# A change to a kernel

A Trainium2 kernel in raw Bass. Each change is traced through the code before it is run; then its result is given, and at the end why.

## The inputs

From the reference program:

~~~python
kernel_name = 'mk_lm_tower_d1_tok_ids256_r4_e57e85'
~~~

The reference program's inputs, by name, type and shape:

~~~text
x: int32 [32, 128]
fside_BS_continuous_positions: float32 [32, 128]
L0_tok_emb: float32 [64, 64]
L0_tok_locality_shapes: float32 [64, 4]
L0_tok_w1: float32 [128, 64, 7]
L0_tok_b1: float32 [128]
L0_tok_w2: float32 [64, 128, 5]
L0_tok_b2: float32 [64]
L0_tok_w3: float32 [1, 64, 3]
L0_tok_b3: float32 [1]
L0_tok_multiscale_widths: float32 [4]
L0_tok_scale_weights: float32 [4]
L0_attn_Wq: float32 [64, 512]
L0_attn_bq: float32 [512]
L0_attn_Wk: float32 [64, 512]
L0_attn_bk: float32 [512]
L0_attn_Wv: float32 [64, 512]
L0_attn_bv: float32 [512]
L0_attn_Wo: float32 [512, 64]
L0_attn_bo: float32 [64]
L0_ffn_Wq_pk: float32 [64, 512]
L0_ffn_pk_keys: float32 [2, 64, 8, 32]
L0_ffn_Wq: float32 [64, 512]
L0_ffn_keys_table: float32 [32768, 64]
L0_ffn_values_table: float32 [32768, 64]
L0_ffn_Wo: float32 [512, 64]
~~~

## The kernel

This version passes the check below. Parts that the changes do not touch are left out, as marked.

~~~python
import math
from contextlib import ExitStack
import numpy as np
import concourse.bass as bass
from concourse import mybir
F32 = mybir.dt.float32
F16 = mybir.dt.float16
I32 = mybir.dt.int32
U32 = mybir.dt.uint32
ALU = mybir.AluOpType
ACT = mybir.ActivationFunctionType
AX_X = mybir.AxisListType.X
B, S, D = 32, 128, 64
VOCAB = 64
C1, C2 = 128, 64
K1, K2, K3 = 7, 5, 3
NSC = 4
H = 8
LAT = 512
NK, DK = 64, 32
TOP = 16
ROWS = NK * NK
HG = H - 1
TG = 128 // TOP
NT = S // TG
QB = 32 // TG
NG = 8
BLOCKS = NT // NG
NV = ROWS // 128
EARLY = ((), (0, 1, 2, 3), (4, 5), ())
LATE = (6, 7)
KVW = 2 * D
PHI = (1.0 + math.sqrt(5.0)) / 2.0
PHI_INV = float(np.float32(1.0 / PHI))
PHI_INT = 1618.0
TTT_SCALE = PHI_INT / 8.0
SIN_C = PHI * math.sqrt(2.0) * 51.85
COS_C = math.pi / PHI
ROUND = 12582912.0
TWO_PI = 6.283185
LN_EPS = 1e-5
LOWEST = -3.4e38
MASKED = -3.0e38
PAIRS_OF = [TOP // (a + 1) for a in range(TOP)]
NCAND = sum(PAIRS_OF)
NPICK = -(-NCAND // 4) * 4
HALF_ROWS = float(ROWS // 2)
LAST_RUNS = PAIRS_OF.index(1)
CONSTS = {}
# ... lines 50 to 55 left out
NCONST = _at
def score_slot(h):
    return 4 * (h % 2) + h // 2
def shape_constants():
    c = np.zeros((128, NCONST), np.float32)
    p = np.arange(128)
    def put(name, value):
        a, b = CONSTS[name]
        c[:, a:b] = value
# ... lines 65 to 71 left out
    put("rowno", np.where(own_token, np.tile(np.arange(NV), TG)[None, :], -1))
# ... lines 73 to 78 left out
def build(nc, d):
    ctx = ExitStack()
    with ctx:
        def sb(name, shape, dt=F32):
            return ctx.enter_context(nc.sbuf_tensor(name, shape, dt))
        def sem(name):
            return ctx.enter_context(nc.semaphore(name))
# ... lines 86 to 104 left out
        f_wpk = sb("f_wpk", [D, LAT])
        pkbd = sb("pkbd", [128, 4, 4 * NK])
        f_wo = sb("f_wo", [128, 4, D])
        last_table = sb("last_table", [128, NV, KVW])
        ones = sb("ones", [1, 128])
        def const(name, parts=128):
            a, b = CONSTS[name]
            return cst[0:parts, a:b]
        ident = const("ident")
        ids = sb("ids", [VOCAB, S], I32)
        pos = sb("pos", [128, S])
# ... lines 116 to 123 left out
        gates = col[:, 5:7]
        width = sb("width", [128, NSC])
        rwidth = sb("rwidth", [128, NSC])
        coef = sb("coef", [128, NSC])
        xd = sb("xd", [128, S])
        z = sb("z", [128, NSC, S])
        turn = sb("turn", [128, NSC, S])
        whole = sb("whole", [128, NSC, S])
        wave = sb("wave", [128, NSC, S])
        gauss = whole
        basis = sb("basis", [128, S])
        amps = sb("amps", [128, D])
# ... lines 136 to 149 left out
        wide_w = wide[:, :, :, :].rearrange("p a h s -> p (a h) s")
        hstat = sb("hstat", [128, 4, H])
        attn_t = sb("attn_t", [128, H, S])
# ... lines 153 to 157 left out
        cand2 = sb("cand2", [128, H, NCAND])
        cand_row = sb("cand_row", [128, H, NPICK], F16)
        best = sb("best", [128, H, TOP])
        best_no = sb("best_no", [128, H, TOP], U32)
        best_nof = sb("best_nof", [128, H, TOP])
        room = sb("room", [128, NT * (128 + TG * NV)])
        picks = (room[:, 0:H * TOP * NPICK // 2].bitcast(F16)
                 .rearrange("p (h r c) -> p h r c", h=H, r=TOP))
        spread_rows = room[:, 0:H * 64].bitcast(F16)
        spread_weight = room[:, H * 128:2 * H * 128]
        hot_q = room[:, 0:NT * 128].rearrange("p (g q) -> p g q", g=NT)
        hot_v = room[:, NT * 128:NT * (128 + TG * NV)].rearrange("p (g c) -> p g c", g=NT)
        row_no = sb("row_no", [128, H, TOP], F16)
        number16 = sb("number16", [128, NPICK], F16)
        blockof16 = sb("blockof16", [128, NT], F16)
        weight = sb("weight", [128, H, TOP])
        rows_t = sb("rows_t", [128, NT, H], U32)
        weight_t = sb("weight_t", [128, NT, H])
        rows_live = sb("rows_live", [128, 2, NT, HG], U32)
        wmask = sb("wmask", [128, NT * HG, 32])
        last_row = sb("last_row", [128, NT])
        last_q = sb("last_q", [128, NT])
        last_v = sb("last_v", [128, NT])
        xt2_1 = sb("xt2_1", [D, S])
        h2_1 = sb("h2_1", [128, D])
        xt2_2 = sb("xt2_2", [D, S])
        h2_2 = sb("h2_2", [128, D])
        gat = sb("gat", [128, NT * HG, KVW])
        kv = sb("kv", [128, H, KVW])
        f_kt = wide[0:D, 3, :, :]
        f_qt = big_c[0:D, :, :]
        f_a = big_a
        f_b = sb("f_b", [128, H, S])
        f_stat = sb("f_stat", [128, 4, H])
        f_t = attn_t
        f_ctx = sb("f_ctx", [128, 4, S])
        out_sb = sb("out_sb", [128, D])
        ps = [ctx.enter_context(nc.psum_tensor(f"bank{i}", [128, 512], F32)) for i in range(2)]
        ps_a, ps_b = ps
        ps_s = ctx.enter_context(nc.psum_tensor("scores", [128, H, S], F32))
        ps_t = ctx.enter_context(nc.psum_tensor("turned", [128, H, S], F32))
        ps_kv = ctx.enter_context(nc.psum_tensor("kvsum", [128, H, KVW], F32))
# ... lines 200 to 205 left out
        ps_out = ps_b[:, 384:384 + D]
        ps_no = ps_t[:, 4, :]
        ps_w = ps_t[:, 5, :]
        ps_last = ps_t[:, 6, :]
        ps_q = ps_s[:, 0:4, :]
        ps_k = ps_s[:, 4:8, :]
        ps_v = ps_t[:, 0:4, :].rearrange("p a b -> p (a b)")
        ps_ctx = ps_a[:, :].rearrange("p (c q) -> p c q", c=4)
        loaded = sem("loaded")
# ... lines 215 to 242 left out
        landed = [sem(f"landed{g}") for g in range(NG)]
        wmask_set, hot_set, sides_found = sem("wmask_set"), sem("hot_set"), sem("sides_found")
        filled, w_copied = sem("filled"), sem("w_copied")
        last_done, last_copied = sem("last_done"), sem("last_copied")
        group_used = [sem(f"group_used{g}") for g in range(NG)]
        kept = sem("kept")
        kv_copied = sem("kv_copied")
        fq_done, fq_copied, fk_done, fk_copied = (
# ... lines 251 to 257 left out
        class Steps:
            def __init__(self, eng, own):
                self.eng, self.own, self.n = eng, own, 0
            def finish(self):
                self.settle()
                self.eng.sem_clear(self.own)
                self.n = 0
            def step(self, ins):
                ins.then_inc(self.own, 1)
                self.n += 1
            def settle(self):
                self.eng.wait_ge(self.own, self.n)
            def link(self, ins):
                self.step(ins)
                self.settle()
        weight_loads = [
# ... lines 274 to 283 left out
            (wo[:, :, :], d["wo"].rearrange("(c p) n -> p c n", p=128)), (bo[:, :], d["bo"][:, :]),
            (f_wq[:, :], d["f_wq"][:, :]), (f_wpk[:, :], d["f_wpk"][:, :]),
            (f_wo[:, :, :], d["f_wo"].rearrange("(c p) n -> p c n", p=128)),
            (last_table[:, :, :], d["table"][HG * ROWS:H * ROWS, :].rearrange("(q v) n -> q v n", v=NV)),
        ]
        key_loads = [(pkbd[DK * (h % 4):DK * (h % 4 + 1), 2 * p + h // 4, NK * (h % 4):NK * (h % 4 + 1)],
                      d["pk"][p, h]) for p in range(2) for h in range(H)]
        N_FIRST = 12
        N_LOADS = 16 * (len(weight_loads) - N_FIRST + len(key_loads))
        def fill_bank(n):
            at = 4 * (n % 2)
            return ps_s[:, at:at + 4, :].rearrange("p a b -> p (a b)")
        block = ctx.enter_context(nc.Block())
        def b_is(b, n):
            return isinstance(b, int) and b == n
        def stages(b):
            return {"search": b < B, "field": b < B - 1, "combine": 1 <= b <= B, "rear": 2 <= b <= B + 1}
        FULL = {"search": True, "field": True, "combine": True, "rear": True}
        LOOP = (2, B - 1)
        def run_slots(eng, slot, loop_end=LOOP[1]):
            for b in range(LOOP[0]):
                slot(b, **stages(b))
            with eng.Fori(LOOP[0], loop_end) as b:
                slot(b, **FULL)
            for b in range(loop_end, B + 2):
                slot(b, **stages(b))
        @block.sync
        def _(sp):
            def load(b):
                sp.dma_start(ids[:, :], d["ids"][bass.ds(b * S, S)].partition_broadcast(VOCAB)).then_inc(ids_in, 16)
                sp.dma_start(pos[:, :], d["pos"][bass.ds(b * S, S)].partition_broadcast(128)).then_inc(pos_in, 16)
            def slot(b, search, field, combine, rear):
                if field and not b_is(b, B - 2):
                    sp.wait_ge(onehot_set, b + 2)
                    sp.wait_ge(z_set, b + 2)
                    load(b + 2)
                if rear:
                    sp.wait_ge(out_set, b - 1)
                    sp.dma_start(d["out"][bass.ds((b - 2) * S, S), :], out_sb[:, :]).then_inc(stored, 16)
            load(0)
            for dst, src in weight_loads[:N_FIRST:2]:
                sp.dma_start(dst, src).then_inc(loaded, 16)
            for dst, src in weight_loads[N_FIRST:]:
                sp.dma_start(dst, src).then_inc(loaded_all, 16)
            sp.wait_ge(ready, 1)
            for dst, src in key_loads:
                sp.dma_start(dst, src).then_inc(loaded_all, 16)
            sp.wait_ge(onehot_set, 1)
            sp.wait_ge(z_set, 1)
            load(1)
            run_slots(sp, slot, B - 2)
            sp.wait_ge(stored, 16 * (B + 1))
        @block.gpsimd
        def _(pool):
# ... lines 338 to 363 left out
        def _(act):
            own = Steps(act, act_step)
            A = nc.scalar.activation
            def gates_and_convolutions(b):
                act.wait_ge(conv1_sum, b + 1)
                A(conv1[:, K2 // 2:K2 // 2 + S], ps_conv1, ACT.Gelu, bias=b1[:, 0:1]).then_inc(conv1_act, 1)
                act.wait_ge(conv2_sum, b + 1)
                A(conv2[:, K3 // 2:K3 // 2 + S], ps_conv2, ACT.Gelu, bias=b2[:, 0:1]).then_inc(conv2_act, 1)
                act.wait_ge(conv3_sum, b + 1)
                A(ECTX, ps_conv3, ACT.Exp, scale=-1.0, bias=neg_b3[:, 0:1]).then_inc(gate_exp, 1)
            def wave_of(b):
                act.wait_ge(turn_set, b + 1)
                A(wave[:, :, :], turn[:, :, :], ACT.Sin, scale=TWO_PI).then_inc(wave_done, 1)
            def gauss_of(b):
                act.wait_ge(looked_up, b + 1)
                own.step(A(EAMP, looked[:, D + 2:D + 3], ACT.Exp, scale=-1.0))
                act.wait_ge(z_set, b + 1)
                own.link(A(gauss[:, :, :], z[:, :, :], ACT.Square))
                A(gauss[:, :, :], gauss[:, :, :], ACT.Exp, scale=-0.5).then_inc(gauss_done, 1)
            def deviation(b, n):
                act.wait_ge(var_set, 2 * b + n + 1)
                A(SD, VAR, ACT.Sqrt, scale=1.0 / D, bias=const("lneps")).then_inc(sd_done, 1)
            def keep_projections(b):
                act.wait_ge(qkv_done, b + 1)
                A(qt[:, :, :], ps_q, ACT.Copy).then_inc(q_copied, 1)
                A(kt[:, :, :], ps_k, ACT.Copy).then_inc(k_copied, 1)
                A(vt[:, :], ps_v, ACT.Copy).then_inc(v_copied, 1)
                act.wait_ge(scores_done, b + 1)
                A(big_a[:, :, :], ps_s[:, :, :], ACT.Abs, scale=TTT_SCALE).then_inc(abs_done, 1)
            def keep_sums(r):
                act.wait_ge(group_used[NG - 1], r + 1)
                A(kv[:, 0:HG, :], ps_kv[:, 0:HG, :], ACT.Copy).then_inc(kv_copied, 1)
            def keep_w(b):
                for n in range(NT // 2):
                    act.wait_ge(filled, NT // 2 * b + n + 1)
                    A(wide_w[:, :, n * 2 * TG:(n + 1) * 2 * TG].rearrange("p v t -> p t v"),
                      fill_bank(n).rearrange("p (t v) -> p t v", v=NV), ACT.Copy).then_inc(w_copied, 1)
            def keep_last(b):
                act.wait_ge(last_done, b + 1)
                A(kv[:, HG, :], ps_last, ACT.Copy).then_inc(last_copied, 1)
            def slot(b, search, field, combine, rear):
                r = b - 2
                if field:
                    gates_and_convolutions(b + 1)
                if search:
                    act.wait_ge(shifted, b + 1)
                    A(big_a[:, :, :], big_d[:, :, :], ACT.Exp).then_inc(exp_done, 1)
                if search:
# ... lines 412 to 415 left out
                    A(big_b[:, :, :], big_b[:, :, :], ACT.Sin, scale=TWO_PI).then_inc(damp_sin, 1)
                    A(big_d[:, :, :], big_a[:, :, :], ACT.Sin, scale=-COS_C, bias=const("halfpi")).then_inc(damp_cos, 1)
                if rear:
                    keep_sums(r)
                    act.wait_ge(fk_done, r + 1)
                    if search:
                        act.wait_ge(damp_turn, b + 1)
                    A(f_kt, ps_t[0:D, :, :], ACT.Copy).then_inc(fk_copied, 1)
                if search:
                    act.wait_ge(turned_done, b + 1)
                    A(attn_t[:, :, :], ps_t[:, :, :], ACT.Copy).then_inc(turned_copied, 1)
                    act.wait_ge(ctx_done, b + 1)
                    A(ctx_t[:, :, :], ps_ctx, ACT.Copy).then_inc(ctx_copied, 1)
                if field:
                    wave_of(b + 1)
                if search:
                    deviation(b, 1)
                    act.wait_ge(pkq_done, b + 1)
                    A(ctx_t[:, :, :], ps_ctx, ACT.Copy).then_inc(pkq_copied, 1)
                if rear:
                    act.wait_ge(fshifted, r + 1)
                    A(f_b[:, :, :], f_a[:, :, :], ACT.Exp).then_inc(fexp_done, 1)
                if field:
                    gauss_of(b + 1)
                if rear:
                    act.wait_ge(fturned_done, r + 1)
                    A(f_t[:, :, :], ps_t[:, :, :], ACT.Copy).then_inc(fturned_copied, 1)
                    act.wait_ge(fctx_done, r + 1)
                    A(f_ctx[:, :, :], ps_ctx, ACT.Copy).then_inc(fctx_copied, 1)
                if combine:
                    keep_w(b - 1)
                if field and not b_is(b, 0):
                    deviation(b + 1, 0)
                if search:
                    act.wait_ge(best_found, b + 1)
                    if combine:
                        act.wait_ge(filled, NT // 2 * b)
                    A(picks, best_nof[:, :, :].unsqueeze(3).to_broadcast([128, H, TOP, NPICK]),
                      ACT.Copy).then_inc(best_spread, 1)
                    act.wait_ge(best_shifted, b + 1)
                    A(weight[:, :, :], weight[:, :, :], ACT.Exp).then_inc(best_exp, 1)
                if combine:
                    keep_last(b - 1)
                if b_is(b, 0):
                    deviation(b + 1, 0)
                if field:
                    keep_projections(b + 1)
                if own.n:
                    own.finish()
            for dst, src in weight_loads[1:N_FIRST:2]:
                act.dma_start(dst, src).then_inc(loaded, 16)
# ... lines 467 to 470 left out
            gauss_of(0)
            deviation(0, 0)
            keep_projections(0)
            own.finish()
            run_slots(act, slot)
        @block.vector
        def _(dve):
            own = Steps(dve, dve_step)
            step, settle, link = own.step, own.settle, own.link
            V = nc.vector
            def over_keys(x):
                return x.unsqueeze(2).to_broadcast([128, H, S])
            def normalise(src, n, b):
                link(V.tensor_reduce(SUM, src, AX_X, ALU.add))
                link(V.tensor_scalar(MEAN, SUM, 1.0 / D, None, ALU.mult))
                link(V.tensor_scalar(xc[:, :], src, MEAN, None, ALU.subtract))
                link(V.tensor_tensor(sq[:, :], xc[:, :], xc[:, :], ALU.mult))
                V.tensor_reduce(VAR, sq[:, :], AX_X, ALU.add).then_inc(var_set, 1)
                dve.wait_ge(sd_done, 2 * b + n + 1)
                step(V.reciprocal(RS, SD))
                link(V.tensor_scalar(VAR, VAR, 1.0 / D, LN_EPS, ALU.mult, ALU.add))
                link(V.tensor_scalar(NEWT, RS, RS, VAR, ALU.mult, ALU.mult))
                link(V.tensor_scalar(NEWT, NEWT, -0.5, 1.5, ALU.mult, ALU.add))
                V.tensor_scalar(xn[:, 0:D], xc[:, :], RS, NEWT, ALU.mult, ALU.mult).then_inc(xn_set, 1)
# ... lines 495 to 508 left out
            def one_hot(b):
                dve.wait_ge(ids_in, 16 * (b + 1))
                V.tensor_scalar(onehot[:, K1 // 2:K1 // 2 + S], ids[:, :], const("vocab", VOCAB), None,
                                ALU.is_equal).then_inc(onehot_set, 1)
            def field_turns(b):
                dve.wait_ge(lookup_done, b + 1)
                V.tensor_copy(looked[:, :], ps_look).then_inc(looked_up, 1)
                dve.wait_ge(looked_up, b + 1)
                step(V.tensor_scalar(CENTER, looked[:, D:D + 1], 0.05, const("bytepos"), ALU.mult, ALU.add))
                link(V.scalar_tensor_tensor(ABSW, looked[:, D + 1:D + 2], -1.0, looked[:, D + 1:D + 2],
                                            ALU.mult, ALU.max))
                step(V.tensor_scalar(width[:, :], scale_width[:, :], ABSW, 1e-5, ALU.mult, ALU.add))
                step(V.tensor_scalar(PHASE, looked[:, D + 3:D + 4], 0.5, 0.25, ALU.mult, ALU.add))
                settle()
                step(V.reciprocal(rwidth[:, :], width[:, :]))
                dve.wait_ge(pos_in, 16 * (b + 1))
                step(V.tensor_scalar(xd[:, :], pos[:, :], CENTER, None, ALU.subtract))
                settle()
                for s in range(NSC):
                    step(V.tensor_scalar(turn[:, s, :], xd[:, :], rwidth[:, s:s + 1], 16.0, ALU.mult, ALU.min))
                settle()
                V.tensor_scalar(z[:, :, :], turn[:, :, :], -16.0, None, ALU.max).then_inc(z_set, 1)
                dve.wait_ge(z_set, b + 1)
                link(V.tensor_scalar(turn[:, :, :], z[:, :, :], PHASE, None, ALU.add))
                link(V.tensor_scalar(whole[:, :, :], turn[:, :, :], ROUND, -ROUND, ALU.add, ALU.add))
                V.tensor_tensor(turn[:, :, :], turn[:, :, :], whole[:, :, :], ALU.subtract).then_inc(turn_set, 1)
            def field_basis(b):
                dve.wait_ge(gate_exp, b + 1)
                dve.wait_ge(gauss_done, b + 1)
                link(V.tensor_scalar(gates, gates_e, 1.0, None, ALU.add))
                link(V.reciprocal(gates, gates))
                step(V.tensor_scalar(coef[:, :], scale_w2[:, :], AMP, None, ALU.mult))
                step(V.tensor_scalar(amps[:, :], looked[:, 0:D], CTX, None, ALU.mult))
                dve.wait_ge(wave_done, b + 1)
                link(V.tensor_tensor(wave[:, :, :], wave[:, :, :], gauss[:, :, :], ALU.mult))
                link(V.tensor_scalar(basis[:, :], wave[:, 0, :], coef[:, 0:1], None, ALU.mult))
                for s in range(1, NSC):
                    ins = V.scalar_tensor_tensor(basis[:, :], wave[:, s, :], coef[:, s:s + 1], basis[:, :],
                                                 ALU.mult, ALU.add)
                    if s < NSC - 1:
                        link(ins)
                ins.then_inc(amps_set, 1)
            def first_norm(b):
                dve.wait_ge(field_done, b + 1)
                link(V.tensor_copy(h1[:, :], ps_field))
                normalise(h1[:, :], 0, b)
                dve.wait_ge(xt_done, 2 * b + 1)
                V.tensor_copy(xt[0:D, :], ps_xt[0:D, :]).then_inc(xt_copied, 1)
            def floors(b):
                dve.wait_ge(abs_done, b + 1)
                link(V.tensor_copy(big_i[:, :, :], big_a[:, :, :]))
                link(V.tensor_tensor(big_b[:, :, :], big_i[:, :, :], big_a[:, :, :], ALU.is_gt))
                link(V.tensor_tensor(big_c[:, :, :], big_i[:, :, :], big_b[:, :, :], ALU.subtract))
# ... lines 562 to 589 left out
            def second_norm(b):
                dve.wait_ge(out_done, b + 1)
                link(V.tensor_tensor(h2[:, :], h1[:, :], ps_out, ALU.add))
                normalise(h2[:, :], 1, b)
                dve.wait_ge(xt_done, 2 * b + 2)
                V.tensor_copy(xt2[:, :], ps_xt[0:D, :]).then_inc(xt_copied, 1)
# ... lines 596 to 604 left out
            def best_pairs(b):
                step(V.tensor_copy(top_nof[:, 0:H, :], top_no[:, 0:H, :]))
                step(V.tensor_scalar(top_nof[:, H:2 * H, :], top_no[:, H:2 * H, :], float(NK), -HALF_ROWS,
                                     ALU.mult, ALU.add))
                settle()
                for src, dst in ((top, cand), (top_nof, cand_row)):
                    at = 0
                    for a in range(LAST_RUNS):
                        n = PAIRS_OF[a]
                        step(V.tensor_tensor(dst[:, :, at:at + n], src[:, H:2 * H, 0:n],
                                             src[:, 0:H, a:a + 1].to_broadcast([128, H, n]), ALU.add))
                        at += n
                    n = TOP - LAST_RUNS
                    step(V.tensor_tensor(dst[:, :, at:at + n], src[:, 0:H, LAST_RUNS:TOP],
                                         src[:, H:2 * H, 0:1].to_broadcast([128, H, n]), ALU.add))
                settle()
                best16(range(H), cand, cand2, best, best_no)
                V.tensor_copy(best_nof[:, :, :], best_no[:, :, :]).then_inc(best_found, 1)
                V.tensor_tensor(weight[:, :, :], best[:, :, :], best[:, :, 0:1].to_broadcast([128, H, TOP]),
                                ALU.subtract).then_inc(best_shifted, 1)
            def spread(src, dst):
                return V.tensor_tensor(dst.rearrange("p (h t r) -> p h t r", h=H, t=TG),
                                       src[:, :, :].unsqueeze(2).to_broadcast([128, H, TG, TOP]),
                                       const("placeof").unsqueeze(1).unsqueeze(3).to_broadcast([128, H, TG, TOP]),
                                       ALU.mult)
            def row_numbers(b):
                flat = picks.rearrange("p h r c -> p (h r) c")
                dve.wait_ge(best_spread, b + 1)
                link(V.tensor_tensor(flat, flat, number16[:, :].unsqueeze(1).to_broadcast([128, H * TOP, NPICK]),
                                     ALU.is_equal))
                link(V.tensor_tensor(picks, picks, cand_row[:, :, :].unsqueeze(2).to_broadcast([128, H, TOP, NPICK]),
                                     ALU.mult))
                for n in (NPICK // 2, NPICK // 4):
                    link(V.tensor_tensor(flat[:, :, 0:n], flat[:, :, 0:n], flat[:, :, n:2 * n], ALU.add))
                with nc.allow_low_precision("a sum of one number and zeros"):
                    link(V.tensor_reduce(row_no[:, :, :].rearrange("p h r -> p (h r)"), flat[:, :, 0:NPICK // 4],
                                         AX_X, ALU.add))
                spread(row_no, spread_rows).then_inc(rows_spread, 1)
                dve.wait_ge(best_exp, b + 1)
                link(V.tensor_reduce(hstat[:, 0, :], weight[:, :, :], AX_X, ALU.add))
                link(V.reciprocal(hstat[:, 1, :], hstat[:, 0, :]))
                link(V.tensor_tensor(weight[:, :, :], weight[:, :, :],
                                     hstat[:, 1, :].unsqueeze(2).to_broadcast([128, H, TOP]), ALU.mult))
                spread(weight, spread_weight).then_inc(picks_set, 1)
            def hand_over(b):
                dve.wait_ge(picks_turned, b + 1)
                if not b_is(b, 0):
                    dve.wait_ge(rows_taken, b)
                step(V.tensor_copy(weight_t[:, :, :], ps_w.rearrange("p (h g) -> p g h", h=H)))
                V.tensor_scalar(rows_t[:, :, :], ps_no.rearrange("p (h g) -> p g h", h=H), HALF_ROWS, None,
                                ALU.add).then_inc(rows_ready, 1)
# ... lines 656 to 668 left out
                ins.then_inc(wmask_set, 1)
            def last_factors(b):
                dve.wait_ge(rows_ready, b + 1)
                link(V.tensor_copy(last_row[:, :], rows_t[:, :, HG]))
                link(V.tensor_scalar(last_q[:, :], last_row[:, :], 1.0 / NV, -0.5 + 0.5 / NV, ALU.mult, ALU.add))
                link(V.tensor_scalar(last_q[:, :], last_q[:, :], ROUND, -ROUND, ALU.add, ALU.add))
                link(V.scalar_tensor_tensor(last_v[:, :], last_q[:, :], -float(NV), last_row[:, :],
                                            ALU.mult, ALU.add))
            def hot_factors(blocks):
                for g in blocks:
                    step(V.tensor_scalar(hot_q[:, g, :], const("number"), last_q[:, g:g + 1],
                                         weight_t[:, g, HG:H], ALU.is_equal, ALU.mult))
                    step(V.tensor_scalar(hot_v[:, g, :], const("rowno"), last_v[:, g:g + 1], None,
                                         ALU.is_equal))
            def slot(b, search, field, combine, rear):
                r = b - 2
                if field:
                    one_hot(b + 1)
                if rear:
# ... lines 688 to 690 left out
                if combine:
                    step(V.tensor_copy(h2_1[:, :], h2[:, :]))
                    step(V.tensor_copy(xt2_1[:, :], xt2[:, :]))
                if rear or combine:
                    settle()
                    dve.sem_inc(kept, 1)
                if search and rear:
                    dve.wait_ge(last_done, b - 1)
                if search:
                    floors(b)
                if rear and combine:
                    hand_over(b - 1)
                if search:
                    lattice_weights(b)
                if search:
# ... lines 706 to 708 left out
                if rear:
                    dve.wait_ge(fq_done, r + 1)
                    V.tensor_scalar(f_qt[:, :, :], ps_s[0:D, :, :], 0.125, None, ALU.mult).then_inc(fq_copied, 1)
                if field:
                    field_turns(b + 1)
                if combine:
                    last_factors(b - 1)
                    hot_factors(range(NT // 2))
                if search:
                    second_norm(b)
                if rear:
                    dve.wait_ge(fsim_done, r + 1)
                    V.tensor_tensor(f_b[:, :, :], ps_s[:, :, :],
                                    const("causal").unsqueeze(1).to_broadcast([128, H, S]),
                                    ALU.add).then_inc(fsim_used, 1)
                    dve.wait_ge(fsim_used, r + 1)
                    link(V.tensor_reduce(f_stat[:, 0, :], f_b[:, :, :], AX_X, ALU.max))
                    V.tensor_tensor(f_a[:, :, :], f_b[:, :, :], over_keys(f_stat[:, 0, :]),
                                    ALU.subtract).then_inc(fshifted, 1)
                if combine:
                    hot_factors(range(NT // 2, NT))
                    settle()
                    dve.sem_inc(hot_set, 1)
                if search:
                    best_of_sides(b)
                if rear:
                    dve.wait_ge(fexp_done, r + 1)
                    link(V.tensor_reduce(f_stat[:, 1, :], f_b[:, :, :], AX_X, ALU.add))
                    link(V.reciprocal(f_stat[:, 2, :], f_stat[:, 1, :]))
                    V.tensor_tensor(f_a[:, :, :], f_b[:, :, :], over_keys(f_stat[:, 2, :]),
                                    ALU.mult).then_inc(fprob_set, 1)
                if field:
                    field_basis(b + 1)
                if search:
                    best_pairs(b)
                if field and not b_is(b, 0):
                    first_norm(b + 1)
                if search:
                    row_numbers(b)
                if b_is(b, 0):
                    hand_over(b)
                    first_norm(b + 1)
                if rear:
                    dve.wait_ge(fout_done, r + 1)
                    dve.wait_ge(stored, 16 * (r + 1))
                    V.tensor_tensor(out_sb[:, :], h2_2[:, :], ps_out, ALU.add).then_inc(out_set, 1)
                    settle()
                    dve.wait_ge(out_set, r + 1)
                own.finish()
# ... lines 758 to 768 left out
            step(V.tensor_copy(number16[:, :], const("number")[:, 0:NPICK]))
            step(V.tensor_copy(blockof16[:, :], const("blockof")))
            V.tensor_scalar(neg_b3[:, :], b3[:, :], -1.0, None, ALU.mult).then_inc(ready, 1)
            settle()
            one_hot(0)
            field_turns(0)
            field_basis(0)
            first_norm(0)
            own.finish()
            run_slots(dve, slot)
        @block.tensor
        def _(pe):
            mm = nc.tensor.matmul
            turn_ = nc.tensor.transpose
            def fixed_wait_first():
                pe.wait_ge(ready, 2)
            def convolve(b):
# ... lines 786 to 799 left out
            def field_product(b):
                pe.wait_ge(amps_set, b + 1)
                mm(ps_field, basis[:, :], amps[:, :], start=True, stop=True).then_inc(field_done, 1)
            def turn_first_norm(b):
                pe.wait_ge(xn_set, 2 * b + 1)
                turn_(ps_xt, xn[:, :], ident).then_inc(xt_done, 1)
            def projections(b):
                pe.wait_ge(xt_copied, 2 * b + 1)
                for c in range(4):
                    mm(ps_q[:, c, :], wq[:, 128 * c:128 * (c + 1)], xt[:, :], start=True, stop=True)
                    mm(ps_k[:, c, :], wk[:, 128 * c:128 * (c + 1)], xt[:, :], start=True, stop=True)
                mm(ps_v, xt[:, :], wv[:, :], start=True, stop=True).then_inc(qkv_done, 1)
            def scores(b):
                pe.wait_ge(q_copied, b + 1)
                pe.wait_ge(k_copied, b + 1)
                for h in range(H):
                    at = D * (h % 2)
                    ins = mm(ps_s[:, score_slot(h), :], qt[at:at + D, h // 2, :], kt[at:at + D, h // 2, :],
                             start=True, stop=True)
                ins.then_inc(scores_done, 1)
            def sum_rows(b, groups):
                for g in groups:
                    pe.wait_ge(landed[g], 16 * BLOCKS * HG * (b + 1))
                    for block in range(g * BLOCKS, (g + 1) * BLOCKS):
                        at = block // QB * 32
                        for h in range(HG):
                            n = block * HG + h
                            ins = mm(ps_kv[at:at + 32, h, :], wmask[:, n, :], gat[:, n, :],
                                     start=(block % QB == 0 and h % 4 == 0),
                                     stop=(block % QB == QB - 1 and h in (3, HG - 1)))
                    ins.then_inc(group_used[g], 1)
            def fill_w(b):
                pe.wait_ge(hot_set, b + 1)
                for n in range(NT // 2):
                    fixed_wait_first()
                    if n >= 2:
                        pe.wait_ge(w_copied, NT // 2 * b + n - 1)
                    for g in (2 * n, 2 * n + 1):
                        at = g % 2 * TG * NV
                        ins = mm(fill_bank(n)[:, at:at + TG * NV], hot_q[:, g, :], hot_v[:, g, :],
                                 start=True, stop=True)
                    ins.then_inc(filled, 1)
            def multiply_last(b):
                fixed_wait_first()
                pe.wait_ge(w_copied, NT // 2 * (b + 1))
                for v in range(NV):
                    ins = mm(ps_last, wide_w[:, v, :], last_table[:, v, :], start=(v == 0), stop=(v == NV - 1))
                ins.then_inc(last_done, 1)
            def turn_picks(b):
                fixed_wait_first()
                if not b_is(b, 0):
                    pe.wait_ge(last_copied, b)
                for src, dst, block_of, is_set in (
                        (spread_rows, ps_no, blockof16[:, :], rows_spread),
                        (spread_weight, ps_w, const("blockof"), picks_set)):
                    pe.wait_ge(is_set, b + 1)
                    for h in range(H):
                        ins = mm(dst[:, h * NT:(h + 1) * NT], src[:, h * 128:(h + 1) * 128],
                                 block_of, start=True, stop=True)
                ins.then_inc(picks_turned, 1)
            def turn_keys(r, free, n):
                pe.wait_ge(free, n)
                pe.wait_ge(kv_copied, r + 1)
                for h in range(H):
                    ins = turn_(ps_t[:, h, :], kv[:, h, :], ident)
                ins.then_inc(fk_done, 1)
            def table_queries(r):
                pe.wait_ge(kept, r + 2)
                for h in range(H):
                    ins = mm(ps_s[0:D, h, :], f_wq[:, D * h:D * (h + 1)], xt2_2[:, :], start=True, stop=True)
                ins.then_inc(fq_done, 1)
            def slot(b, search, field, combine, rear):
# ... lines 872 to 874 left out
                if rear and not search:
                    fixed_wait_first()
                    table_queries(r)
                    sum_rows(r, LATE)
                    turn_keys(r, rows_ready, B)
                elif rear:
                    sum_rows(r, LATE)
                    turn_keys(r, v_copied, b + 1)
                    fixed_wait_first()
                    pe.wait_ge(scores_used, b + 1)
                    table_queries(r)
                if rear:
                    pe.wait_ge(fk_copied, r + 1)
                if search:
# ... lines 889 to 902 left out
                    for c in range(4):
                        mm(ps_out, ctx_t[:, c, :], wo[:, c, :], start=(c == 0), stop=False)
                    mm(ps_out, ones[:, :], bo[:, :], start=False, stop=True).then_inc(out_done, 1)
                if rear:
                    pe.wait_ge(fq_copied, r + 1)
# ... lines 908 to 941 left out
                if combine:
                    if search:
                        pe.wait_ge(sides_found, b + 1)
                    if rear:
                        pe.wait_ge(fsim_used, r + 1)
                    fill_w(b - 1)
                if field:
                    field_product(b + 1)
                if combine:
                    multiply_last(b - 1)
                if b_is(b, 0):
                    turn_picks(b)
                if field:
                    turn_first_norm(b + 1)
                    fixed_wait_first()
                    pe.wait_ge(sims_copied, b + 1)
                    projections(b + 1)
                if combine:
                    sum_rows(b - 1, EARLY[2])
                if field:
                    scores(b + 1)
                if rear:
                    pe.wait_ge(fctx_copied, r + 1)
                    for c in range(4):
                        ins = mm(ps_out, f_ctx[:, c, :], f_wo[:, c, :], start=(c == 0), stop=(c == 3))
                    ins.then_inc(fout_done, 1)
                if combine:
# ... lines 969 to 980 left out
def kernel(**inputs):
# ... lines 982 to 1010 left out
    for name, value in layout.items():
        value = np.ascontiguousarray(value)
        arrays[f"in_{name}"] = value
        d[name] = nc.dram_tensor(f"in_{name}", value.shape, mybir.dt.from_np(value.dtype), kind="ExternalInput").ap()
    d["out"] = nc.dram_tensor("out", (B * S, D), F32, kind="ExternalOutput").ap()
# ... lines 1016 to 1019 left out
~~~

## The check

Each version is built for the chip and then run in the instruction-level simulator with its race detector on. The run must end, and the outputs must be finite and agree with the reference within bounds. A version can fail by a data race, a semaphore race, a deadlock, NaN or inf, wrong values, a read of memory that it has not written, or a refusal by the build. The simulator fills memory that was never written with NaN and refuses most reads of bytes that still belong to an earlier tile.

## Change 1, to the kernel above

~~~diff
--- before.py
+++ after.py
@@ -20,13 +20,17 @@
 NK, DK = 64, 32
 TOP = 16
 ROWS = NK * NK
-HG = H - 1
+HM = 2
+HG = H - HM
 TG = 128 // TOP
 NT = S // TG
 QB = 32 // TG
 NG = 8
 BLOCKS = NT // NG
 NV = ROWS // 128
+PV = 4
+PARTS = NV // PV
+PBUF = 4
 EARLY = ((), (0, 1, 2, 3), (4, 5), ())
 LATE = (6, 7)
 KVW = 2 * D
@@ -105,7 +109,7 @@
         f_wpk = sb("f_wpk", [D, LAT])
         pkbd = sb("pkbd", [128, 4, 4 * NK])
         f_wo = sb("f_wo", [128, 4, D])
-        last_table = sb("last_table", [128, NV, KVW])
+        last_table = sb("last_table", [128, PBUF, PV, KVW])
         ones = sb("ones", [1, 128])
         def const(name, parts=128):
             a, b = CONSTS[name]
@@ -129,7 +133,7 @@
         z = sb("z", [128, NSC, S])
         turn = sb("turn", [128, NSC, S])
         whole = sb("whole", [128, NSC, S])
-        wave = sb("wave", [128, NSC, S])
+        wave = turn
         gauss = whole
         basis = sb("basis", [128, S])
         amps = sb("amps", [128, D])
@@ -161,10 +165,11 @@
         best_no = sb("best_no", [128, H, TOP], U32)
         best_nof = sb("best_nof", [128, H, TOP])
         room = sb("room", [128, NT * (128 + TG * NV)])
-        picks = (room[:, 0:H * TOP * NPICK // 2].bitcast(F16)
+        picks_room = sb("picks_room", [128, H * TOP * NPICK // 2])
+        picks = (picks_room[:, :].bitcast(F16)
                  .rearrange("p (h r c) -> p h r c", h=H, r=TOP))
-        spread_rows = room[:, 0:H * 64].bitcast(F16)
-        spread_weight = room[:, H * 128:2 * H * 128]
+        spread_rows = picks_room[:, 0:H * 64].bitcast(F16)
+        spread_weight = picks_room[:, H * 128:2 * H * 128]
         hot_q = room[:, 0:NT * 128].rearrange("p (g q) -> p g q", g=NT)
         hot_v = room[:, NT * 128:NT * (128 + TG * NV)].rearrange("p (g c) -> p g c", g=NT)
         row_no = sb("row_no", [128, H, TOP], F16)
@@ -175,9 +180,9 @@
         weight_t = sb("weight_t", [128, NT, H])
         rows_live = sb("rows_live", [128, 2, NT, HG], U32)
         wmask = sb("wmask", [128, NT * HG, 32])
-        last_row = sb("last_row", [128, NT])
-        last_q = sb("last_q", [128, NT])
-        last_v = sb("last_v", [128, NT])
+        last_row = sb("last_row", [128, NT, HM])
+        last_q = sb("last_q", [128, NT, HM])
+        last_v = sb("last_v", [128, NT, HM])
         xt2_1 = sb("xt2_1", [D, S])
         h2_1 = sb("h2_1", [128, D])
         xt2_2 = sb("xt2_2", [D, S])
@@ -187,7 +192,7 @@
         f_kt = wide[0:D, 3, :, :]
         f_qt = big_c[0:D, :, :]
         f_a = big_a
-        f_b = sb("f_b", [128, H, S])
+        f_b = attn_t
         f_stat = sb("f_stat", [128, 4, H])
         f_t = attn_t
         f_ctx = sb("f_ctx", [128, 4, S])
@@ -206,7 +211,7 @@
         ps_out = ps_b[:, 384:384 + D]
         ps_no = ps_t[:, 4, :]
         ps_w = ps_t[:, 5, :]
-        ps_last = ps_t[:, 6, :]
+        ps_last = ps_t[:, 6:6 + HM, :]
         ps_q = ps_s[:, 0:4, :]
         ps_k = ps_s[:, 4:8, :]
         ps_v = ps_t[:, 0:4, :].rearrange("p a b -> p (a b)")
@@ -244,6 +249,7 @@
         wmask_set, hot_set, sides_found = sem("wmask_set"), sem("hot_set"), sem("sides_found")
         filled, w_copied = sem("filled"), sem("w_copied")
         last_done, last_copied = sem("last_done"), sem("last_copied")
+        table_in, table_used = sem("table_in"), sem("table_used")
         group_used = [sem(f"group_used{g}") for g in range(NG)]
         kept = sem("kept")
         kv_copied = sem("kv_copied")
@@ -284,7 +290,6 @@
             (wo[:, :, :], d["wo"].rearrange("(c p) n -> p c n", p=128)), (bo[:, :], d["bo"][:, :]),
             (f_wq[:, :], d["f_wq"][:, :]), (f_wpk[:, :], d["f_wpk"][:, :]),
             (f_wo[:, :, :], d["f_wo"].rearrange("(c p) n -> p c n", p=128)),
-            (last_table[:, :, :], d["table"][HG * ROWS:H * ROWS, :].rearrange("(q v) n -> q v n", v=NV)),
         ]
         key_loads = [(pkbd[DK * (h % 4):DK * (h % 4 + 1), 2 * p + h // 4, NK * (h % 4):NK * (h % 4 + 1)],
                       d["pk"][p, h]) for p in range(2) for h in range(H)]
@@ -312,11 +317,22 @@
             def load(b):
                 sp.dma_start(ids[:, :], d["ids"][bass.ds(b * S, S)].partition_broadcast(VOCAB)).then_inc(ids_in, 16)
                 sp.dma_start(pos[:, :], d["pos"][bass.ds(b * S, S)].partition_broadcast(128)).then_inc(pos_in, 16)
+            def load_part(n):
+                head, part = divmod(n, PARTS)
+                table = d["table"][(HG + head) * ROWS:(HG + head + 1) * ROWS, :]
+                sp.dma_start(last_table[:, n % PBUF, :, :],
+                             table.rearrange("(q v) n -> q v n", v=NV)[:, part * PV:(part + 1) * PV, :]
+                             ).then_inc(table_in, 16)
             def slot(b, search, field, combine, rear):
                 if field and not b_is(b, B - 2):
                     sp.wait_ge(onehot_set, b + 2)
                     sp.wait_ge(z_set, b + 2)
                     load(b + 2)
+                if combine:
+                    for part in range(HM * PARTS):
+                        if part >= PBUF or not b_is(b, 1):
+                            sp.wait_ge(table_used, HM * PARTS * (b - 1) + part - PBUF + 1)
+                        load_part(part)
                 if rear:
                     sp.wait_ge(out_set, b - 1)
                     sp.dma_start(d["out"][bass.ds((b - 2) * S, S), :], out_sb[:, :]).then_inc(stored, 16)
@@ -388,19 +404,22 @@
                 A(qt[:, :, :], ps_q, ACT.Copy).then_inc(q_copied, 1)
                 A(kt[:, :, :], ps_k, ACT.Copy).then_inc(k_copied, 1)
                 A(vt[:, :], ps_v, ACT.Copy).then_inc(v_copied, 1)
+            def keep_scores(b):
                 act.wait_ge(scores_done, b + 1)
                 A(big_a[:, :, :], ps_s[:, :, :], ACT.Abs, scale=TTT_SCALE).then_inc(abs_done, 1)
             def keep_sums(r):
                 act.wait_ge(group_used[NG - 1], r + 1)
                 A(kv[:, 0:HG, :], ps_kv[:, 0:HG, :], ACT.Copy).then_inc(kv_copied, 1)
-            def keep_w(b):
+            def keep_w(b, m):
+                if m > 0:
+                    act.wait_ge(last_done, HM * b + m)
                 for n in range(NT // 2):
-                    act.wait_ge(filled, NT // 2 * b + n + 1)
+                    act.wait_ge(filled, NT // 2 * (HM * b + m) + n + 1)
                     A(wide_w[:, :, n * 2 * TG:(n + 1) * 2 * TG].rearrange("p v t -> p t v"),
                       fill_bank(n).rearrange("p (t v) -> p t v", v=NV), ACT.Copy).then_inc(w_copied, 1)
             def keep_last(b):
-                act.wait_ge(last_done, b + 1)
-                A(kv[:, HG, :], ps_last, ACT.Copy).then_inc(last_copied, 1)
+                act.wait_ge(last_done, HM * (b + 1))
+                A(kv[:, HG:H, :], ps_last, ACT.Copy).then_inc(last_copied, 1)
             def slot(b, search, field, combine, rear):
                 r = b - 2
                 if field:
@@ -443,23 +462,25 @@
                     act.wait_ge(fctx_done, r + 1)
                     A(f_ctx[:, :, :], ps_ctx, ACT.Copy).then_inc(fctx_copied, 1)
                 if combine:
-                    keep_w(b - 1)
+                    keep_w(b - 1, 0)
                 if field and not b_is(b, 0):
                     deviation(b + 1, 0)
                 if search:
                     act.wait_ge(best_found, b + 1)
-                    if combine:
-                        act.wait_ge(filled, NT // 2 * b)
                     A(picks, best_nof[:, :, :].unsqueeze(3).to_broadcast([128, H, TOP, NPICK]),
                       ACT.Copy).then_inc(best_spread, 1)
                     act.wait_ge(best_shifted, b + 1)
                     A(weight[:, :, :], weight[:, :, :], ACT.Exp).then_inc(best_exp, 1)
                 if combine:
-                    keep_last(b - 1)
+                    keep_w(b - 1, 1)
                 if b_is(b, 0):
                     deviation(b + 1, 0)
                 if field:
                     keep_projections(b + 1)
+                if combine:
+                    keep_last(b - 1)
+                if field:
+                    keep_scores(b + 1)
                 if own.n:
                     own.finish()
             for dst, src in weight_loads[1:N_FIRST:2]:
@@ -471,6 +492,7 @@
             gauss_of(0)
             deviation(0, 0)
             keep_projections(0)
+            keep_scores(0)
             own.finish()
             run_slots(act, slot)
         @block.vector
@@ -552,6 +574,7 @@
                 dve.wait_ge(field_done, b + 1)
                 link(V.tensor_copy(h1[:, :], ps_field))
                 normalise(h1[:, :], 0, b)
+            def keep_xt(b):
                 dve.wait_ge(xt_done, 2 * b + 1)
                 V.tensor_copy(xt[0:D, :], ps_xt[0:D, :]).then_inc(xt_copied, 1)
             def floors(b):
@@ -627,13 +650,15 @@
                                        src[:, :, :].unsqueeze(2).to_broadcast([128, H, TG, TOP]),
                                        const("placeof").unsqueeze(1).unsqueeze(3).to_broadcast([128, H, TG, TOP]),
                                        ALU.mult)
-            def row_numbers(b):
+            def pick_rows(b):
                 flat = picks.rearrange("p h r c -> p (h r) c")
                 dve.wait_ge(best_spread, b + 1)
                 link(V.tensor_tensor(flat, flat, number16[:, :].unsqueeze(1).to_broadcast([128, H * TOP, NPICK]),
                                      ALU.is_equal))
                 link(V.tensor_tensor(picks, picks, cand_row[:, :, :].unsqueeze(2).to_broadcast([128, H, TOP, NPICK]),
                                      ALU.mult))
+            def row_numbers(b):
+                flat = picks.rearrange("p h r c -> p (h r) c")
                 for n in (NPICK // 2, NPICK // 4):
                     link(V.tensor_tensor(flat[:, :, 0:n], flat[:, :, 0:n], flat[:, :, n:2 * n], ALU.add))
                 with nc.allow_low_precision("a sum of one number and zeros"):
@@ -669,16 +694,16 @@
                 ins.then_inc(wmask_set, 1)
             def last_factors(b):
                 dve.wait_ge(rows_ready, b + 1)
-                link(V.tensor_copy(last_row[:, :], rows_t[:, :, HG]))
-                link(V.tensor_scalar(last_q[:, :], last_row[:, :], 1.0 / NV, -0.5 + 0.5 / NV, ALU.mult, ALU.add))
-                link(V.tensor_scalar(last_q[:, :], last_q[:, :], ROUND, -ROUND, ALU.add, ALU.add))
-                link(V.scalar_tensor_tensor(last_v[:, :], last_q[:, :], -float(NV), last_row[:, :],
+                link(V.tensor_copy(last_row[:, :, :], rows_t[:, :, HG:H]))
+                link(V.tensor_scalar(last_q[:, :, :], last_row[:, :, :], 1.0 / NV, -0.5 + 0.5 / NV, ALU.mult, ALU.add))
+                link(V.tensor_scalar(last_q[:, :, :], last_q[:, :, :], ROUND, -ROUND, ALU.add, ALU.add))
+                link(V.scalar_tensor_tensor(last_v[:, :, :], last_q[:, :, :], -float(NV), last_row[:, :, :],
                                             ALU.mult, ALU.add))
-            def hot_factors(blocks):
+            def hot_factors(m, blocks):
                 for g in blocks:
-                    step(V.tensor_scalar(hot_q[:, g, :], const("number"), last_q[:, g:g + 1],
-                                         weight_t[:, g, HG:H], ALU.is_equal, ALU.mult))
-                    step(V.tensor_scalar(hot_v[:, g, :], const("rowno"), last_v[:, g:g + 1], None,
+                    step(V.tensor_scalar(hot_q[:, g, :], const("number"), last_q[:, g, m:m + 1],
+                                         weight_t[:, g, HG + m:HG + m + 1], ALU.is_equal, ALU.mult))
+                    step(V.tensor_scalar(hot_v[:, g, :], const("rowno"), last_v[:, g, m:m + 1], None,
                                          ALU.is_equal))
             def slot(b, search, field, combine, rear):
                 r = b - 2
@@ -695,7 +720,7 @@
                     settle()
                     dve.sem_inc(kept, 1)
                 if search and rear:
-                    dve.wait_ge(last_done, b - 1)
+                    dve.wait_ge(last_done, HM * (b - 1))
                 if search:
                     floors(b)
                 if rear and combine:
@@ -713,7 +738,7 @@
                     field_turns(b + 1)
                 if combine:
                     last_factors(b - 1)
-                    hot_factors(range(NT // 2))
+                    hot_factors(0, range(NT // 2))
                 if search:
                     second_norm(b)
                 if rear:
@@ -726,7 +751,7 @@
                     V.tensor_tensor(f_a[:, :, :], f_b[:, :, :], over_keys(f_stat[:, 0, :]),
                                     ALU.subtract).then_inc(fshifted, 1)
                 if combine:
-                    hot_factors(range(NT // 2, NT))
+                    hot_factors(0, range(NT // 2, NT))
                     settle()
                     dve.sem_inc(hot_set, 1)
                 if search:
@@ -741,13 +766,24 @@
                     field_basis(b + 1)
                 if search:
                     best_pairs(b)
+                if combine:
+                    settle()
+                    dve.wait_ge(filled, NT // 2 * (HM * (b - 1) + 1))
+                    hot_factors(1, range(NT))
+                    settle()
+                    dve.sem_inc(hot_set, 1)
                 if field and not b_is(b, 0):
                     first_norm(b + 1)
+                if search:
+                    pick_rows(b)
+                if field and not b_is(b, 0):
+                    keep_xt(b + 1)
                 if search:
                     row_numbers(b)
                 if b_is(b, 0):
                     hand_over(b)
                     first_norm(b + 1)
+                    keep_xt(b + 1)
                 if rear:
                     dve.wait_ge(fout_done, r + 1)
                     dve.wait_ge(stored, 16 * (r + 1))
@@ -774,6 +810,7 @@
             field_turns(0)
             field_basis(0)
             first_norm(0)
+            keep_xt(0)
             own.finish()
             run_slots(dve, slot)
         @block.tensor
@@ -828,23 +865,30 @@
                                      start=(block % QB == 0 and h % 4 == 0),
                                      stop=(block % QB == QB - 1 and h in (3, HG - 1)))
                     ins.then_inc(group_used[g], 1)
-            def fill_w(b):
-                pe.wait_ge(hot_set, b + 1)
+            def fill_w(b, m):
+                pe.wait_ge(hot_set, HM * b + m + 1)
                 for n in range(NT // 2):
                     fixed_wait_first()
-                    if n >= 2:
-                        pe.wait_ge(w_copied, NT // 2 * b + n - 1)
+                    if n >= 2 or m > 0:
+                        pe.wait_ge(w_copied, NT // 2 * (HM * b + m) + n - 1)
                     for g in (2 * n, 2 * n + 1):
                         at = g % 2 * TG * NV
                         ins = mm(fill_bank(n)[:, at:at + TG * NV], hot_q[:, g, :], hot_v[:, g, :],
                                  start=True, stop=True)
                     ins.then_inc(filled, 1)
-            def multiply_last(b):
+            def multiply_last(b, m):
                 fixed_wait_first()
-                pe.wait_ge(w_copied, NT // 2 * (b + 1))
-                for v in range(NV):
-                    ins = mm(ps_last, wide_w[:, v, :], last_table[:, v, :], start=(v == 0), stop=(v == NV - 1))
-                ins.then_inc(last_done, 1)
+                pe.wait_ge(w_copied, NT // 2 * (HM * b + m + 1))
+                for part in range(PARTS):
+                    n = m * PARTS + part
+                    fixed_wait_first()
+                    pe.wait_ge(table_in, 16 * (HM * PARTS * b + n + 1))
+                    for v in range(part * PV, (part + 1) * PV):
+                        ins = mm(ps_last[:, m, :], wide_w[:, v, :], last_table[:, n % PBUF, v % PV, :],
+                                 start=(v == 0), stop=(v == NV - 1))
+                    ins.then_inc(table_used, 1)
+                pe.wait_ge(table_used, HM * PARTS * b + (m + 1) * PARTS)
+                pe.sem_inc(last_done, 1)
             def turn_picks(b):
                 fixed_wait_first()
                 if not b_is(b, 0):
@@ -944,19 +988,23 @@
                         pe.wait_ge(sides_found, b + 1)
                     if rear:
                         pe.wait_ge(fsim_used, r + 1)
-                    fill_w(b - 1)
+                    fill_w(b - 1, 0)
                 if field:
                     field_product(b + 1)
                 if combine:
-                    multiply_last(b - 1)
+                    multiply_last(b - 1, 0)
+                    fill_w(b - 1, 1)
                 if b_is(b, 0):
                     turn_picks(b)
                 if field:
                     turn_first_norm(b + 1)
                     fixed_wait_first()
                     pe.wait_ge(sims_copied, b + 1)
+                    if combine:
+                        pe.wait_ge(w_copied, NT // 2 * HM * b)
                     projections(b + 1)
                 if combine:
+                    multiply_last(b - 1, 1)
                     sum_rows(b - 1, EARLY[2])
                 if field:
                     scores(b + 1)
~~~

### Trace

1. The diff in order.
 - Constants: HM=2, HG=6, PV=4, PARTS=8, PBUF=4.
 - `last_table` becomes a ring of [128, 4, 4, 128].
 - `wave = turn` and `f_b = attn_t` become aliases.
 - `picks`, `spread_rows` and `spread_weight` move from `room` to `picks_room`.
 - `last_row/q/v` gain a head axis; `ps_last` covers slots 6 and 7 of `ps_t`.
 - New semaphores are `table_in` and `table_used`; the preload of `last_table` is gone.
 - SP: `load_part`, 16 DMAs per combine slot.
 - ACT: `keep_w(b, m)`, `keep_last` of two heads, `keep_scores` split off, the `filled` wait before `picks` removed.
 - DVE: `keep_xt` and `pick_rows` split off, `hot_factors(m, ...)`, a second `hot_set`, the `last_done` wait scaled.
 - PE: `fill_w` and `multiply_last` per head, and a `w_copied` wait before `projections`.

2. Space and shapes. NCAND=50 and NPICK=52, so `picks_room` is 8*16*52/2 = 3328 floats, 13312 B. `spread_weight` ends at 2048, inside it. Savings per partition: `last_table` 8192, `wave` 2048, `f_b` 4096, `wmask` 2048, `gat` 8192. The total falls.

3. `wave = turn`. ACT's Sin reads and writes the same elements after `turn_set`. DVE multiplies after `wave_done`. Does the next `field_turns` write `turn` before the last `basis` read ends? `first_norm` waits `field_done`, which follows PE's wait on `amps_set`, carried by that last read. Ordered.

4. `f_b = attn_t`. Is the search context product still reading `attn_t` when DVE writes `f_b`? `second_norm(b)` waits `out_done`, issued by PE after `ctx_done`'s matmuls, and it precedes the write. Later, ACT writes `f_t` after `fturned_done`, which follows `fprob_set`, carried by DVE's last read of `f_b`. In slots without search the preceding reader is the previous `fctx`, and DVE has waited `fout_done` since. No overlap.

5. `picks_room`, with the `filled` wait removed. That wait guarded `hot_q`, which is no longer in these bytes. The remaining readers are PE's `turn_picks(b-1)` matmuls. `hand_over(b-1)` waits `picks_turned` at b before DVE can raise `best_found`, and ACT writes `picks` only after that. For b=1, `hand_over(0)` ran in slot 0. The removal is covered.

6. `room` for two heads. `hot_factors(1)` waits `filled` at 8*(2(b-1)+1): 8 at b=1, 24 at b=2, exactly head 0's fills. `hot_factors(0)` of slot b follows `hand_over(b-1)` for b>=2, whose `picks_turned` comes from PE after `fill_w(b-2, 1)`; matmuls complete in program order. In slot 32, without search, `rows_ready` still brings that order. `hot_set` reaches 2(b-1)+1 and then 2(b-1)+2, as `fill_w` expects.

7. `ps_s` banks. In `fill_w(b-1, 1)`, n=0 waits 8(2b-1)-1, head 0's copy of n=6, the last user of bank 0; n=1 waits for n=7. `projections` overwrite both banks after `w_copied` >= 16b, which is all 16 copies. `wide_w` is rewritten by `keep_w(…, 1)` only after `last_done` >= 2(b-1)+1.

8. `ps_last`. Slots 4 to 7 of `ps_t` are one 2 KiB bank. Head 1's `start` clears that bank's bits, but the Trainium skill's PSUM page says bits are cleared, not data, and head 0's group is already complete. `keep_last` waits 2b, and `ps_v` lies in the other bank. `turn_picks` waits `last_copied`. No interleaved group appears.

9. Is there a cycle in slot b? ACT: `keep_w(0)`, `deviation`, `best_found`, `picks`, `keep_w(1)`, projections copies, `keep_last`, `keep_scores`. DVE: `best_pairs`, wait `filled`, hot(1), `first_norm`, `pick_rows`, `keep_xt`. PE: fill(0), field, multiply(0), fill(1), turn, projections, multiply(1), scores. DVE's `filled` wait needs only `keep_w(0)`, which precedes `deviation`. `deviation` needs `var_set`, given after hot(1). `keep_xt` needs fill(1), which needs `keep_w(1)`, which needs nothing from `keep_xt`. `keep_last` needs multiply(1), which PE issues before `scores`. SP's parts depend on `z_set` of the same slot and on PE only. At b=0 the combine pieces are absent. No cycle in the printed lines.

10. The ring's reuse. At b=1, parts 0 to 3 load with no wait; part 4 waits `table_used` >= 1, part 15 waits 12. At b=2, part 0 waits 16-3 = 13, which is the use of the earlier part 12 in the same slot 0. At b=32, part 0 waits 16*31-3 = 493. The increments ride on PE matmuls, in order. Reuse after reading is right.

11. The ring's arrival. Every part uses `.then_inc(table_in, 16)` on the one semaphore, and PE waits `16 * (HM * PARTS * b + n + 1)` part by part. How many DMAs are in flight? At b=1 SP issues parts 0, 1, 2 and 3 back to back, with nothing between. PE's first wait is `table_in` >= 16. A DMA's 16 is made of +1 steps from up to 16 engines that finish independently. Can the 16 be met without part 0 wholly landed? The Trainium skill's DMA page states that two DMAs in flight sharing one semaphore let such a wait pass early, from the later one's engine completions, and asks for one semaphore per in-flight slot. Sharing SP's queue does not help: the same page says completion is not FIFO per issuing engine.

12. Does another line close this? `table_used` orders part n only after the use of part n-4, so up to four remain in flight in every later slot too. `w_copied`, waited before by PE, says nothing of the DMAs. Elsewhere one load at a time is in flight: `load(b + 2)` follows `onehot_set` and `z_set` for the previous load, and DVE waits `stored` before `out_set`. `landed` is one semaphore per group, awaited at that group's total. `loaded_all` carries a total, N_LOADS. `table_in` alone has intermediate waits with several DMAs pending. The suspicion stands.

13. Left-out lines: `gather`, `weight_masks`, parts of `slot` and `lattice_weights` use HG or `wide` unseen; they are not guessed at.

14. Weighing. Aliases, room, banks and counts close. The `table_in` wait of 16 can be met by a mixture of increments from parts 0 to 3, on the first combine slot. The same fault implies a possible data race on `last_table`, but the ambiguous wait itself is what a detector would meet first. The forecast is a semaphore race; a pass would require the simulator to complete one queue's DMAs in order and accept that as ordering.

Verdict before the run: it fails with a semaphore race (chance of passing: 14 in 100).

### Result

The version failed with a semaphore race.

~~~text
SemaphoreRace: PE (I-4056) waits for semaphore $174 table_in >= 16, which can be met by SP (I-100) (incremented it to 16) and also by SP (I-103) (incremented it to 64): on hardware the wait may pass after either.
~~~

## Trying a fix

Step 11 found this fault. PE's `table_in >= 16` is its wait for part 0; SP (I-100) brings the count to 16, and SP (I-103) to 64, the sum of four loads in flight. The repair needs one semaphore per ring slot, since a slot reloads only after `table_used`. No other printed load shares the slip.

~~~diff
--- before.py
+++ after.py
@@ -250,5 +250,6 @@
         filled, w_copied = sem("filled"), sem("w_copied")
         last_done, last_copied = sem("last_done"), sem("last_copied")
-        table_in, table_used = sem("table_in"), sem("table_used")
+        table_in = [sem(f"table_in{i}") for i in range(PBUF)]
+        table_used = sem("table_used")
         group_used = [sem(f"group_used{g}") for g in range(NG)]
         kept = sem("kept")
@@ -323,5 +324,5 @@
                 sp.dma_start(last_table[:, n % PBUF, :, :],
                              table.rearrange("(q v) n -> q v n", v=NV)[:, part * PV:(part + 1) * PV, :]
-                             ).then_inc(table_in, 16)
+                             ).then_inc(table_in[n % PBUF], 16)
             def slot(b, search, field, combine, rear):
                 if field and not b_is(b, B - 2):
@@ -883,5 +884,5 @@
                     n = m * PARTS + part
                     fixed_wait_first()
-                    pe.wait_ge(table_in, 16 * (HM * PARTS * b + n + 1))
+                    pe.wait_ge(table_in[n % PBUF], 16 * (HM * PARTS // PBUF * b + n // PBUF + 1))
                     for v in range(part * PV, (part + 1) * PV):
                         ins = mm(ps_last[:, m, :], wide_w[:, v, :], last_table[:, n % PBUF, v % PV, :],
~~~

Each ring slot takes four loads per combine slot, so its waits are 16 * (4 * b + n // 4 + 1). The next load of that slot waits for `table_used` of the part read from it, hence it is ordered after PE's wait, and only one load per semaphore is pending. Three more semaphores should fit. The remaining risk is a second fault that this one hid, above all in left-out lines or in the new aliases. Chance of passing: 72 in 100.

The patched version passed the check.

The run confirms that the patch cures the fault: each ring slot now has its own count, with at most one load pending on it, and the simulator accepts the new targets; the patched version was not run on a chip. No order is added among the loads, and the cost is three more semaphores: up to four loads may still be in flight across the ring. The printed code shows no other place to mend.

## Why change 1 failed

By the Trainium skill's page on DMA, up to 16 engines complete a load independently and completion is not FIFO per issuing engine, so loads in flight together that are awaited one by one need a semaphore each. Before the change `last_table` was loaded once, on `loaded_all`; a wait for its total N_LOADS, which stands in left-out lines, leaves no partial count to mistake. On hardware PE could multiply a part not fully landed; this was not run on a chip.

The trace in hindsight. The forecast was right. Step 11 decided it, and step 12 showed that `table_used` leaves up to four loads pending. Step 9 is too narrow where it says that SP's parts depend on `z_set` and on PE only: SP also waits for `onehot_set` in the same slot and, for the earlier slot's store, for `out_set`, both raised by DVE; neither closes a cycle. Its claim that DVE's `filled` wait needs only `keep_w(0)` is too narrow as well: PE's `fill_w(b - 1, 0)` also waits for `hot_set` and, with search or rear, for `sides_found` or `fsim_used`; DVE raises `hot_set` and `fsim_used` before its `filled` wait. Recounted: 3328 floats are 13312 B; part 4 waits 1, part 15 waits 12, part 0 waits 13 at b=2 and 493 at b=32; the `filled` waits are 8 and 24. The message settles step 14's doubt whether the checker accepts one queue's order here: for these loads' increments of `table_in` it does not. The order claims of steps 4, 6 and 9 rest partly on left-out lines of `slot`, and step 12's survey of the other semaphores on lines left out elsewhere; the patched version bears them out in the simulator only. The possible data race on `last_table` named in step 14 is the same fault and is gone there.

To carry over. When a one-time load becomes a ring of DMAs, count the loads in flight on each semaphore at every intermediate wait; if more than one can be pending there, give each ring slot its own semaphore, or hold the next load back until the one before has landed.
